# A change to a kernel

A Trainium2 kernel in Tile for eight cores. Each change is traced through the code before it is run; then its result is given, and at the end why.

## The inputs

From the reference program:

~~~python
kernel_name = 'mk_seq_preln_d1_jaxref_r8_923712'
_drawn_inputs = setup_float32
def setup_float32(seed: int=0):
    np.random.seed(seed)
    _w = jnp.asarray
    def _L0_attn_setup():
        import jax, jax.numpy as jnp
        import numpy as np
        D_MODEL = 128
        D_STATE = 16
        D_CONV = 4
        EXPAND = 2
        D_INNER = EXPAND * D_MODEL
        DT_RANK = (D_MODEL + 15) // 16
        BATCH = 2
        SEQLEN = 256
        key = jax.random.key(0)
        ks = jax.random.split(key, 8)
        s = lambda k, shape, scale: jax.random.normal(k, shape, dtype=jnp.float32) * scale
        return {'x': s(ks[0], (BATCH, SEQLEN, D_MODEL), 1.0), 'W_in': s(ks[1], (D_MODEL, 2 * D_INNER), D_MODEL ** (-0.5)), 'conv_w': s(ks[2], (D_INNER, 1, D_CONV), 0.3), 'conv_b': jnp.zeros((D_INNER,), dtype=jnp.float32), 'W_x': s(ks[3], (D_INNER, DT_RANK + 2 * D_STATE), D_INNER ** (-0.5)), 'W_dt': s(ks[4], (DT_RANK, D_INNER), 2.0 * DT_RANK ** (-0.5)), 'b_dt': s(ks[5], (D_INNER,), 0.1), 'A_log': jnp.log(jnp.tile(jnp.arange(1, D_STATE + 1, dtype=jnp.float32), (D_INNER, 1))), 'D': jnp.ones((D_INNER,), dtype=jnp.float32), 'W_out': s(ks[6], (D_INNER, D_MODEL), D_INNER ** (-0.5))}
    _L0_attn_in = _L0_attn_setup()
    def _L0_ffn_setup():
        import jax, jax.numpy as jnp
        import numpy as np
        B, T, C = (4, 256, 128)
        E, FF, TOPK = (8, 256, 2)
        key = jax.random.key(0)
        k1, k2, k3, k4 = jax.random.split(key, 4)
        s_in = 1.0 / np.sqrt(C)
        s_ff = 1.0 / np.sqrt(FF)
        return {'x': jax.random.normal(k1, (B, T, C), dtype=jnp.float32), 'gate_w': jax.random.normal(k2, (E, C), dtype=jnp.float32) * s_in, 'w1': jax.random.normal(k3, (E, FF, C), dtype=jnp.float32) * s_in, 'w2': jax.random.normal(k4, (E, C, FF), dtype=jnp.float32) * s_ff}
    _L0_ffn_in = _L0_ffn_setup()
    _d = {'L0_attn_x': _L0_attn_in['x'], 'L0_attn_W_in': _L0_attn_in['W_in'], 'L0_attn_conv_w': _L0_attn_in['conv_w'], 'L0_attn_conv_b': _L0_attn_in['conv_b'], 'L0_attn_W_x': _L0_attn_in['W_x'], 'L0_attn_W_dt': _L0_attn_in['W_dt'], 'L0_attn_b_dt': _L0_attn_in['b_dt'], 'L0_attn_A_log': _L0_attn_in['A_log'], 'L0_attn_D': _L0_attn_in['D'], 'L0_attn_W_out': _L0_attn_in['W_out'], 'L0_ffn_gate_w': _L0_ffn_in['gate_w'], 'L0_ffn_w1': _L0_ffn_in['w1'], 'L0_ffn_w2': _L0_ffn_in['w2']}
    _x0 = _d['L0_attn_x']
    _d['L0_attn_x'] = jax.random.normal(jax.random.fold_in(jax.random.key(0), 1), (32, 256, 128), dtype=_x0.dtype)
    del _x0
    return _d
def setup_float32(seed=0):
    import zlib
    import numpy as np
    out = dict(_drawn_inputs(seed))
    spreads = {'L0_attn_conv_b': (0.0, 0.1), 'L0_attn_D': (1.0, 0.2)}
    factors = {'L0_attn_b_dt': 3.332}
    for name, (base, spread) in spreads.items():
        noise = np.random.default_rng([zlib.crc32(name.encode()), seed]).standard_normal(out[name].shape)
        drawn = base * np.exp(spread * noise) if base else spread * noise
        out[name] = jnp.asarray(drawn.astype(out[name].dtype))
    for name, factor in factors.items():
        out[name] = (out[name] * factor).astype(out[name].dtype)
    return out
def setup_inputs():
    return {k: jnp.asarray(v).astype(jnp.bfloat16) for k, v in setup_float32(0).items()}
~~~

## The kernel

This version passes the check below.

~~~python
import concourse.bass as bass
import concourse.tile as tile
from concourse import mybir
from contextlib import ExitStack
F32 = mybir.dt.float32
BF = mybir.dt.bfloat16
AF = mybir.ActivationFunctionType
ALU = mybir.AluOpType
ET = mybir.EngineType
PSUM = bass.MemoryType.PSUM
NE = 8
NS = 16
UNITS = [(0, 1), (1, 1), (2, 1), (3, 1)]
def tok(ap, j):
    base = (j // 2) * 256
    return ap[:, base + j % 2:base + 256:2]
def input_shard_spec():
    return {"L0_attn_x": (("core_a", "core_b", "hbm"), None, None)}
def kernel(tc, ins, outs):
    nc = tc.nc
    out = outs[0]
    x_d = ins["L0_attn_x"]
    groups = [list(range(8))]
    nu = len(UNITS)
    with ExitStack() as es:
        cp = es.enter_context(tc.sbuf_pool(name="const", bufs=1))
        hp = es.enter_context(tc.sbuf_pool(name="head", bufs=2))
        wp = es.enter_context(tc.sbuf_pool(name="work", bufs=2))
        dp = es.enter_context(tc.tile_pool(name="dscr", bufs=1, space=bass.MemoryType.DRAM))
        pb = es.enter_context(tc.tile_pool(name="pb", bufs=3, space=PSUM))
        py = es.enter_context(tc.tile_pool(name="py", bufs=2, space=PSUM))
        pm = es.enter_context(tc.tile_pool(name="pm", bufs=3, space=PSUM))
        x_sb = {}
        for u, (s0, ns) in enumerate(UNITS):
            x_sb[u] = cp.tile([128, 2 * ns, 128], BF, name=f"x{u}")
        def load_x(u, eng):
            s0, ns = UNITS[u]
            eng.dma_start(out=x_sb[u][:].rearrange("p (s j) c -> p s (j c)", j=2),
                          in_=x_d[s0:s0 + ns, :, :].rearrange("s (p j) c -> p s (j c)", j=2))
        load_x(0, nc.sync)
        cw1 = cp.tile([1, 1024], BF, name="cw1")
        nc.scalar.dma_start(out=cw1[:], in_=ins["L0_attn_conv_w"][:, :, :].rearrange("d o k -> o (d k)"))
        w_in = cp.tile([128, 512], BF, name="w_in")
        nc.sync.dma_start(out=w_in[:], in_=ins["L0_attn_W_in"][:, :])
        a_log = cp.tile([128, 2, NS], BF, name="a_log")
        nc.scalar.dma_start(out=a_log[:], in_=ins["L0_attn_A_log"][:, :].rearrange("(j p) n -> p j n", p=128))
        smb = cp.tile([6, 128], BF, name="smb")
        for i, k in enumerate(["L0_attn_conv_b", "L0_attn_b_dt", "L0_attn_D"]):
            nc.sync.dma_start(out=smb[2 * i:2 * i + 2, :], in_=ins[k][:].rearrange("(j p) -> j p", p=128))
        load_x(1, nc.sync)
        w_x = cp.tile([128, 2, 40], BF, name="w_x")
        nc.sync.dma_start(out=w_x[:], in_=ins["L0_attn_W_x"][:, :].rearrange("(j p) n -> p j n", p=128))
        w_dt = cp.tile([8, 256], BF, name="w_dt")
        nc.sync.dma_start(out=w_dt[:], in_=ins["L0_attn_W_dt"][:, :])
        load_x(2, nc.sync)
        load_x(3, nc.sync)
        w_out = cp.tile([128, 2, 128], BF, name="w_out")
        gw = cp.tile([8, 128], BF, name="gw")
        w1 = cp.tile([128, NE, 2, 128], BF, name="w1")
        w2 = cp.tile([128, NE, 256], BF, name="w2")
        ones = cp.tile([128, 128], BF, name="ones")
        nc.vector.memset(ones[:], 1.0)
        ident = cp.tile([128, 128], BF, name="ident")
        nc.gpsimd.affine_select(out=ident[:], in_=ones[:], pattern=[[1, 128]], compare_op=ALU.is_equal,
                                fill=0.0, base=0, channel_multiplier=-1)
        mhalf = cp.tile([128, 4], F32, name="mhalf")
        nc.vector.memset(mhalf[:], -0.5)
        eps = cp.tile([128, 1], F32, name="eps")
        nc.vector.memset(eps[:], 1e-5)
        sm = cp.tile([128, 3, 2], F32, name="sm")
        negA = cp.tile([128, 2, NS], F32, name="negA")
        expA = cp.tile([128, 2, NS], F32, name="expA")
        wk = [cp.tile([128, 4, 128], BF, name=f"wk{i}") for i in range(2)]
        dD = cp.tile([128, 2, 128], BF, name="dD")
        wxT = cp.tile([8, 256], BF, name="wxT")
        wxd = cp.tile([128, 2, 256], BF, name="wxd")
        gT = cp.tile([128, 8], BF, name="gT")
        w1T = cp.tile([128, NE, 256], BF, name="w1T")
        w2T = cp.tile([128, NE, 2, 128], BF, name="w2T")
        def warm(n, w=128):
            ps = pm.tile([128, 128], F32, name="ps_w", tag="mm")
            for i in range(n):
                nc.tensor.matmul(ps[:, 0:w], lhsT=ones[:], rhs=ones[:, 0:w], start=True, stop=True)
        S = {}
        for u, (s0, ns) in enumerate(UNITS):
            S[u] = dict(ntt=2 * ns, T=256 * ns, ns=ns, s0=s0, G=2 // ns)
        clk = {"A": 0.0, "V": 0.0, "P": 0.0, "T": 0.0}
        def E(e, dur, dep=0.0):
            clk[e] = max(clk[e], dep) + dur
            return clk[e] + 0.1
        def vec(n, fast=False):
            return 0.068 + n * (0.00052 if fast else 0.00104)
        def act(n, ptr=False):
            return (0.145 if ptr else 0.055) + n * 0.00083
        def pe(n):
            return n * 0.0005
        def act_free(cost):
            if eptr[0] >= NSTEP or gcur[0] < 0:
                return clk["A"] + cost < clk["V"] + (0.6 if gcur[0] < NSTEP else 0.0)
            return eptr[0] - gcur[0] >= 7 and clk["A"] < clk["V"] + 1.0
        def copy(out_, in_, n, dep, force=None):
            if (act_free(act(n) - vec(n)) if force is None else force == "A"):
                nc.scalar.copy(out_, in_)
                return E("A", act(n), dep)
            nc.vector.tensor_copy(out_, in_)
            return E("V", vec(n), dep)
        def ln_stats(u, src, tag, on_act, dep):
            ntt = S[u]["ntt"]
            st = wp.tile([128, ntt, 6], F32, name="st", tag="st" + tag)
            mv = wp.tile([128, ntt, 2], F32, name="mv", tag="mv" + tag)
            for j in range(ntt):
                nc.vector.bn_stats(out=st[:, j, :], in_=src[:, j, :])
            for j in range(ntt):
                nc.vector.bn_aggr(out=mv[:, j, :], in_=st[:, j, :])
            t = E("V", 0.28 * ntt + 0.1, dep)
            rs = wp.tile([128, ntt], F32, name="rstd", tag="rstd" + tag)
            if on_act:
                nc.scalar.activation(out=rs[:], in_=mv[:, :, 1], func=AF.Ln, bias=eps[:])
                nc.scalar.activation(out=rs[:], in_=rs[:], func=AF.Exp, scale=-0.5)
            else:
                nc.vector.tensor_scalar(out=rs[:], in0=mv[:, :, 1], scalar1=1e-5, scalar2=None, op0=ALU.add)
                nc.gpsimd.tensor_tensor(out=rs[:], in0=rs[:], in1=mhalf[:, 0:ntt], op=ALU.pow)
                t = E("P", 1.0, E("V", 0.07))
            return mv, rs, t
        def ln_apply(u, src, dst, mv, rs, dep):
            ntt = S[u]["ntt"]
            for j in range(ntt):
                nc.vector.tensor_scalar(out=dst[:, j, :], in0=src[:, j, :], scalar1=mv[:, j, 0:1],
                                        scalar2=rs[:, j:j + 1], op0=ALU.subtract, op1=ALU.mult)
            return E("V", 0.22 * ntt, dep)
        def head_a(u):
            d = S[u]
            ntt, ns = d["ntt"], d["ns"]
            mv, rs, t = ln_stats(u, x_sb[u], "a", u == 0, 0.0)
            yield t
            xln = hp.tile([128, ntt, 128], BF, name="xln", tag="xln", bufs=2)
            t = ln_apply(u, x_sb[u], xln, mv, rs, t)
            yield t
            xT = hp.tile([128, ns, 260], BF, name=f"xT{u}", bufs=1)
            nc.gpsimd.memset(xT[:, :, 0:4], 0.0)
            ps = pm.tile([128, ns, 256], BF, name="ps_t", tag="mm")
            for j in range(ntt):
                nc.tensor.transpose(ps[:, j // 2, (j % 2) * 128:(j % 2) * 128 + 128], xln[:, j, :], ident[:])
            t = E("T", pe(128 * ntt), t)
            yield t
            nc.vector.tensor_copy(xT[:, :, 4:260].rearrange("p s (q j) -> p s j q", j=2), ps[:].rearrange("p s (j q) -> p s j q", j=2))
            d["xT"] = xT
            yield E("V", vec(256 * ns), t)
        def head_u(u):
            d = S[u]
            ntt, T, ns, xT = d["ntt"], d["T"], d["ns"], d["xT"]
            uu = d["u"] = hp.tile([128, 2, T], BF, name=f"uu{u}", bufs=1)
            for dt in range(2):
                ps = pm.tile([128, T], F32, name="ps_c", tag="mm")
                for k in range(4):
                    nc.tensor.matmul(ps[:].rearrange("p (s t) -> p s t", s=ns), lhsT=wk[dt][:, k, :],
                                     rhs=xT[:, :, 1 + k:257 + k], start=(k == 0), stop=(k == 3))
                t = E("T", pe(4 * T))
                nc.scalar.activation(out=uu[:, dt, :], in_=ps[:], func=AF.Silu, bias=sm[:, 0, dt:dt + 1])
                t = E("A", act(T, True), t)
                yield t
        def head_r(u):
            d = S[u]
            T, ns = d["T"], d["ns"]
            d["rs"] = hp.tile([128, 2, T], BF, name=f"rs{u}", bufs=1)
            for dt in range(2):
                ps = pm.tile([128, T], F32, name="ps_r", tag="mm")
                nc.tensor.matmul(ps[:].rearrange("p (s t) -> p s t", s=ns), lhsT=w_in[:, 256 + dt * 128:384 + dt * 128],
                                 rhs=d["xT"][:, :, 4:260], start=True, stop=True)
                nc.scalar.activation(out=d["rs"][:, dt, :], in_=ps[:], func=AF.Silu)
                t = E("A", act(T), E("T", pe(T)))
                yield 0.0
        def head_x(u):
            d = S[u]
            ntt, T, uu = d["ntt"], d["T"], d["u"]
            psb = pm.tile([128, ntt, NS], F32, name="ps_B", tag="mm")
            for j in range(ntt):
                for dt in range(2):
                    nc.tensor.matmul(psb[:, j, :], lhsT=tok(uu[:, dt, :], j), rhs=w_x[:, dt, 8:24],
                                     start=(dt == 0), stop=(dt == 1))
            t = E("T", 0.08 * ntt)
            ps = pm.tile([NS, T], F32, name="ps_x", tag="mm")
            for dt in range(2):
                nc.tensor.matmul(ps[:], lhsT=w_x[:, dt, 24:40], rhs=uu[:, dt, :], start=(dt == 0), stop=(dt == 1))
            t2 = E("T", pe(2 * T))
            yield t
            bt = d["bt"] = hp.tile([128, ntt, NS], BF, name=f"bt{u}", bufs=1)
            nc.vector.tensor_copy(bt[:], psb[:])
            E("V", 0.12, t)
            d["diag"] = hp.tile([128, ntt, NS, 128], BF, name=f"diag{u}", bufs=1)
            if u > 0:
                pool_q.append((u, diag_all(u, 4)))
            dbc = hp.tile([NS, T], BF, name=f"dbc{u}", bufs=1)
            t = copy(dbc[:], ps[:], T, t2, "V" if u == 0 else None)
            scr = dp.tile([NS, T], BF, name=f"scr{u}")
            nc.sync.dma_start(out=scr[:], in_=dbc[:])
            crep = d["crep"] = hp.tile([128, NS, T], BF, name=f"crep{u}", bufs=1)
            for q in range(4):
                nc.sync.dma_start(out=crep[:, 4 * q:4 * q + 4, :], in_=scr[4 * q:4 * q + 4, :].partition_broadcast(128))
            yield t
        def head_d(u):
            d = S[u]
            T, uu = d["T"], d["u"]
            dl = d["dl_"] = hp.tile([128, 2, T], BF, name=f"dl{u}", bufs=1)
            for dt in range(2):
                ps = pm.tile([128, T], F32, name="ps_d", tag="mm")
                for j in range(2):
                    nc.tensor.matmul(ps[:], lhsT=wxd[:, j, dt * 128:(dt + 1) * 128], rhs=uu[:, j, :], start=(j == 0), stop=(j == 1))
                nc.scalar.activation(out=dl[:, dt, :], in_=ps[:], func=AF.Softplus, bias=sm[:, 1, dt:dt + 1])
                t = E("A", act(T, True), E("T", pe(2 * T)))
                yield t
        def head_e(u):
            d = S[u]
            ntt, T, ns, dl = d["ntt"], d["T"], d["ns"], d["dl_"]
            du = hp.tile([128, 2, T], BF, name="du", tag="du", bufs=1)
            duT = d["duT"] = hp.tile([128, ntt, 256], BF, name=f"duT{u}", bufs=1)
            pst = pm.tile([128, ntt, 256], BF, name="ps_t2", tag="mm")
            for dt in range(2):
                if dt == 1 and u == 0:
                    warm(6)
                nc.vector.tensor_tensor(out=du[:, dt, :], in0=dl[:, dt, :], in1=d["u"][:, dt, :], op=ALU.mult)
                for j in range(ntt):
                    nc.tensor.transpose(pst[:, j, dt * 128:(dt + 1) * 128], tok(du[:, dt, :], j), ident[:])
            for s in range(ns):
                nc.vector.memset(dl[:, :, s * 256:s * 256 + 1], 1e30)
            d["dl"] = dl
            t = E("V", 2 * vec(T, True) + 0.05)
            d["t_dl"] = t
            t = E("T", pe(T * 2), t)
            yield t
            t = copy(duT[:], pst[:], 2 * T, t, "V" if u == 0 else None)
            d["t_duT"] = t
            d["yg"] = hp.tile([128, 2, T], BF, name=f"yg{u}", bufs=1)
            d["ready"] = True
            yield t
        def diag(u, n0, n1):
            d = S[u]
            for j in range(d["ntt"]):
                nc.gpsimd.affine_select(out=d["diag"][:, j, n0:n1, :], in_=d["bt"][:, j, n0:n1, None].to_broadcast([128, n1 - n0, 128]),
                                        pattern=[[0, n1 - n0], [1, 128]], compare_op=ALU.is_equal, fill=0.0, base=0,
                                        channel_multiplier=-1)
                d["t_diag"] = E("P", 0.1 + 0.122 * (n1 - n0))
                if j == d["ntt"] - 1:
                    d["ndiag"] = n1
                yield 0.0
        def diag_all(u, step):
            for n0 in range(0, NS, step):
                yield from diag(u, n0, n0 + step)
        STEPS = []
        for u in range(nu):
            for dt in range(2):
                for n in range(0, NS, S[u]["G"]):
                    STEPS.append((u, dt, n))
        NSTEP = len(STEPS)
        at_, bt_, ht_, yt = {}, {}, {}, {}
        hct = []
        ygq = []
        eptr = [0]
        def emit_exp():
            k = eptr[0]
            u, dt, n = STEPS[k]
            d = S[u]
            T, G = d["T"], d["G"]
            a = wp.tile([128, G, T], F32, name="a", tag="a", bufs=16)
            for i in range(G):
                nc.scalar.activation(out=a[:, i, :], in_=d["dl"][:, dt, :], func=AF.Exp, scale=negA[:, dt, n + i:n + i + 1])
            at_[k] = (a, E("A", G * (0.188 + 0.00083 * T), d["t_dl"]))
            eptr[0] += 1
        def emit_b(g):
            u, dt, n = STEPS[g]
            d = S[u]
            T, G = d["T"], d["G"]
            b = pb.tile([128, 512], F32, name="b", tag="b")
            for i in range(G):
                for j in range(d["ntt"]):
                    nc.tensor.matmul(tok(b[:, i * T:(i + 1) * T], j), lhsT=d["duT"][:, j, dt * 128:(dt + 1) * 128],
                                     rhs=d["diag"][:, j, n + i, :], start=True, stop=True)
            bt_[g] = (b, E("T", 0.25, max(d["t_duT"], d["t_diag"] if d["ndiag"] <= n + G else 0.0)))
        def emit_scan(g):
            h = wp.tile([128, 512], BF, name="h", tag="h", bufs=8)
            a, ta = at_.pop(g)
            b, tb = bt_.pop(g)
            nc.vector.tensor_tensor_scan(out=h[:], data0=a[:].rearrange("p g t -> p (g t)"), data1=b[:],
                                         initial=0.0, op0=ALU.mult, op1=ALU.add)
            ht_[g] = (h, E("V", 1.12, max(ta, tb)))
        def emit_hc(g):
            u, dt, n = STEPS[g]
            d = S[u]
            hc = wp.tile([128, 512], BF, name="hc", tag="hc", bufs=10)
            h, th = ht_.pop(g)
            if g < NSTEP - 3 and clk["P"] < clk["V"] + PLAG:
                eng = nc.gpsimd
                t = E("P", 1.11, th)
            else:
                eng = nc.vector
                t = E("V", 0.335, th)
            eng.tensor_tensor(out=hc[:], in0=h[:], in1=d["crep"][:, n:n + d["G"], :].rearrange("p g t -> p (g t)"), op=ALU.mult)
            hct.append((g, hc, t))
        def emit_y():
            g, hc, th = hct.pop(0)
            u, dt, n = STEPS[g]
            d = S[u]
            T, G = d["T"], d["G"]
            if n == 0:
                yt[(u, dt)] = py.tile([128, T], F32, name="y", tag="y")
            y = yt[(u, dt)]
            for i in range(G):
                nc.tensor.matmul(y[:], lhsT=ident[:], rhs=hc[:, i * T:(i + 1) * T], start=(n + i == 0), stop=False)
            t = E("T", pe(512), th)
            if n + G == NS:
                nc.tensor.matmul(y[:], lhsT=dD[:, dt, :], rhs=d["u"][:, dt, :], start=False, stop=True)
                t = E("T", pe(T))
                ygq.append((u, dt, t))
        def emit_yg():
            u, dt, t = ygq.pop(0)
            d = S[u]
            nc.vector.tensor_tensor(out=d["yg"][:, dt, :], in0=yt.pop((u, dt))[:], in1=d["rs"][:, dt, :], op=ALU.mult)
            t = E("V", vec(d["T"]), t)
            if dt == 1:
                tasks.append([t, mk_moe(u)])
        def tail_a(u):
            d = S[u]
            ntt, T = d["ntt"], d["T"]
            po = pm.tile([128, ntt, 128], F32, name="ps_o", tag="mm")
            for j in range(ntt):
                for dt in range(2):
                    nc.tensor.matmul(po[:, j, :], lhsT=tok(d["yg"][:, dt, :], j), rhs=w_out[:, dt, :],
                                     start=(dt == 0), stop=(dt == 1))
            t = E("T", pe(256 * ntt))
            yield t
            x1 = d["x1"] = hp.tile([128, ntt, 128], F32, name="x1")
            nc.vector.tensor_tensor(out=x1[:], in0=po[:], in1=x_sb[u][:], op=ALU.add)
            t = E("V", vec(128 * ntt), t)
            mv, rs, t = ln_stats(u, x1, "b", False, t)
            yield t
            xn = hp.tile([128, ntt, 128], BF, name="xn", tag="xln", bufs=2)
            t = ln_apply(u, x1, xn, mv, rs, t)
            yield t
            ps = pm.tile([128, T], BF, name="ps_t3", tag="mm")
            for j in range(ntt):
                nc.tensor.transpose(ps[:, j * 128:(j + 1) * 128], xn[:, j, :], ident[:])
            t = E("T", pe(T), t)
            yield t
            xnT = d["xnT"] = hp.tile([128, T], BF, name="xnT")
            t = copy(xnT[:], ps[:], T, t)
            yield t
            pr = pm.tile([128, ntt, NE], F32, name="ps_g", tag="mm")
            for j in range(ntt):
                nc.tensor.matmul(pr[:, j, :], lhsT=xnT[:, j * 128:(j + 1) * 128], rhs=gT[:], start=True, stop=True)
            d["pr"] = pr
            d["t_pr"] = E("T", 0.06 * ntt, t)
        def router(u):
            d = S[u]
            ntt = d["ntt"]
            sc = wp.tile([128, ntt, NE], F32, name="sc", tag="sc")
            nc.vector.tensor_copy(sc[:], d["pr"][:])
            mx = wp.tile([128, ntt, 8], F32, name="mx", tag="mx")
            rp = wp.tile([128, ntt, 8], F32, name="rp", tag="rp")
            for j in range(ntt):
                nc.vector.max(out=mx[:, j, :], in_=sc[:, j, :])
            ms = wp.tile([128, ntt], F32, name="ms", tag="ms")
            nc.vector.tensor_tensor(out=ms[:], in0=mx[:, :, 0], in1=mx[:, :, 1], op=ALU.add)
            ex = wp.tile([128, ntt, NE], F32, name="ex", tag="ex")
            nc.vector.scalar_tensor_tensor(out=ex[:], in0=ms[:, :, None].to_broadcast([128, ntt, NE]), scalar=-0.5, in1=sc[:],
                                           op0=ALU.mult, op1=ALU.add)
            nc.vector.memset(mx[:, :, 2:8], 3e38)
            d["t_ex"] = E("V", 0.4 + 0.1 * ntt, d["t_pr"])
            for j in range(ntt):
                nc.vector.match_replace(out=rp[:, j, :], in_to_replace=mx[:, j, :], in_values=sc[:, j, :], imm_value=-3e38)
            nc.vector.tensor_tensor(out=rp[:], in0=rp[:], in1=sc[:], op=ALU.not_equal)
            E("V", 0.1 + 0.15 * ntt)
            d.update(ex=ex, rp=rp)
        def gate_act(u):
            d = S[u]
            nc.scalar.activation(out=d["ex"][:], in_=d["ex"][:], func=AF.Tanh)
            d["t_ex"] = E("A", 0.2, d["t_ex"])
        def gate_fin(u):
            d = S[u]
            ex, rp = d["ex"], d["rp"]
            cw = d["cw"] = hp.tile([128, d["ntt"], NE], F32, name="cw")
            nc.vector.tensor_scalar(out=ex[:], in0=ex[:], scalar1=0.5, scalar2=0.5, op0=ALU.mult, op1=ALU.add)
            nc.vector.tensor_tensor(out=cw[:], in0=ex[:], in1=rp[:], op=ALU.mult)
            E("V", 0.25, d["t_ex"])
        def moe(u, free=False):
            d = S[u]
            ntt, T = d["ntt"], d["T"]
            ph, th = (pb, "b") if free else (pm, "mm")
            acc = py.tile([128, ntt, 128], F32, name="acc", tag="y")
            W = 2 if T == 256 else 1
            hs, pe_, ye, tt = {}, {}, {}, {}
            def up(k):
                hk = wp.tile([128, W, 2, T], BF, name="hs", tag="hs", bufs=3)
                for e in range(W * k, W * k + W):
                    hs[e] = hk[:, e - W * k, :, :]
                    for f in range(2):
                        if W == 1 or f == 0:
                            ps = ph.tile([128, W, T], F32, name="ps_h", tag=th)
                        nc.tensor.matmul(ps[:, f % W, :], lhsT=w1T[:, e, f * 128:(f + 1) * 128], rhs=d["xnT"][:], start=True, stop=True)
                        t = E("T", pe(T))
                        if W == 1:
                            nc.scalar.activation(out=hs[e][:, f, :], in_=ps[:, 0, :], func=AF.Silu)
                            tt[k] = E("A", act(T), t)
                    if W == 2:
                        nc.scalar.activation(out=hs[e], in_=ps[:], func=AF.Silu)
                        tt[k] = E("A", act(2 * T), t)
            def down(k):
                pe_[k] = pm.tile([128, ntt, W, 128], F32, name="ps_e", tag="mm")
                for w in range(W):
                    e = W * k + w
                    for j in range(ntt):
                        for f in range(2):
                            nc.tensor.matmul(pe_[k][:, j, w, :], lhsT=hs[e][:, f, j * 128:(j + 1) * 128], rhs=w2T[:, e, f, :],
                                             start=(f == 0), stop=(f == 1))
                    hs.pop(e)
                return E("T", pe(T * 2 * W), tt[k])
            def scale(k, t):
                ye[k] = wp.tile([128, ntt, W, 128], BF, name="ye", tag="ye", bufs=2)
                src = pe_.pop(k)
                if act_free(0.25 * ntt * W - 0.6):
                    for j in range(ntt):
                        for w in range(W):
                            nc.scalar.activation(out=ye[k][:, j, w, :], in_=src[:, j, w, :], func=AF.Copy, scale=d["cw"][:, j, W * k + w:W * k + w + 1])
                    return E("A", 0.25 * ntt * W, t)
                nc.vector.tensor_tensor(out=ye[k][:], in0=src[:], in1=d["cw"][:, :, W * k:W * k + W, None].to_broadcast([128, ntt, W, 128]), op=ALU.mult)
                return E("V", vec(512), t)
            K = NE // W
            up(0)
            router(u)
            gate_act(u)
            up(1)
            t = down(0)
            yield t
            gate_fin(u)
            for k in range(K):
                t = scale(k, t)
                if k + 2 < K:
                    up(k + 2)
                if k + 1 < K:
                    t2 = down(k + 1)
                yield max(t, t2) if k + 1 < K else t
                y_ = ye.pop(k)
                for w in range(W):
                    nc.tensor.matmul(acc[:], lhsT=ident[:], rhs=y_[:, :, w, :], start=(k == 0 and w == 0), stop=(k == K - 1 and w == W - 1))
                E("T", pe(512), t)
                if k + 1 < K:
                    t = t2
            ob = d["ob"] = hp.tile([128, ntt, 128], BF, name="ob")
            t = clk["T"] + 0.1
            yield t
            nc.vector.tensor_tensor(out=ob[:], in0=acc[:], in1=d["x1"][:], op=ALU.add)
            E("V", vec(128 * ntt), t)
        def send(u):
            d = S[u]
            ntt, ns, s0 = d["ntt"], d["ns"], d["s0"]
            ev = cp.tile([128, 8, ntt * 128], BF, name=f"ev{u}")
            ob = d["ob"]
            with tc.collective(replica_groups=groups, shared_outs=[ev[:]], sems=1) as cc:
                (rv,) = cc.sems
                cc.remote_dma_broadcast_einops(ev[:], ob[:].rearrange("p j c -> p (j c)"), remote_sem=rv, repeat="R p f -> S p R f")
                cc.wait_inc(rv, 16, acquire=[ev[:]])
            ov = out[:, :, :].rearrange("(r s) l c -> r s l c", r=8)
            for s in range(ns):
                nc.sync.dma_start(out=ov[:, s0 + s, :, :].rearrange("r (p j) c -> p r (j c)", j=2),
                                  in_=ev[:, :, s * 256:(s + 1) * 256])
        def setup_a():
            nc.scalar.preload_act_table_set("natural_log_exp_and_others")
        def setup_b():
            nc.scalar.activation(out=expA[:], in_=a_log[:], func=AF.Exp)
            nc.scalar.preload_act_table(AF.Silu)
        def setup_k():
            for dt in range(2):
                pc = pm.tile([128, 128, 4], F32, name="ps_cw", tag="mm")
                nc.tensor.matmul(pc[:].rearrange("p d k -> p (d k)"), lhsT=ones[0:1, :], rhs=cw1[:, dt * 512:(dt + 1) * 512], start=True, stop=True)
                nc.vector.tensor_tensor(out=wk[dt][:], in0=pc[:].rearrange("p d k -> p k d"), in1=w_in[:, None, dt * 128:(dt + 1) * 128].to_broadcast([128, 4, 128]), op=ALU.mult)
                yield 0.0
        def setup_s():
            pg = pm.tile([128, 6], BF, name="ps_sm", tag="mm")
            nc.tensor.transpose(pg[:], smb[:], ident[0:6, 0:6])
            nc.vector.tensor_copy(sm[:].rearrange("p i j -> p (i j)"), pg[:])
        def setup_x():
            pg = pm.tile([8, 256], BF, name="ps_wx", tag="mm")
            for j in range(2):
                nc.tensor.transpose(pg[:, j * 128:(j + 1) * 128], w_x[:, j, 0:8], ident[:])
            nc.vector.tensor_copy(wxT[:], pg[:])
            yield 0.0
            px = pm.tile([128, 2, 256], F32, name="ps_wxd", tag="mm")
            for j in range(2):
                nc.tensor.matmul(px[:, j, :], lhsT=wxT[:, j * 128:(j + 1) * 128], rhs=w_dt[:], start=True, stop=True)
            nc.vector.tensor_copy(wxd[:], px[:])
            yield 0.0
        def setup_c():
            nc.sync.dma_start(out=w_out[:], in_=ins["L0_attn_W_out"][:, :].rearrange("(j p) c -> p j c", p=128))
            nc.sync.dma_start(out=gw[:], in_=ins["L0_ffn_gate_w"][:, :])
            nc.sync.dma_start(out=w1[:], in_=ins["L0_ffn_w1"][:, :, :].rearrange("e (j p) c -> p e j c", p=128))
            nc.sync.dma_start(out=w2[:], in_=ins["L0_ffn_w2"][:, :, :].rearrange("e c f -> c e f"))
        def setup_w():
            pg = pm.tile([128, 8], BF, name="ps_gt", tag="mm")
            nc.tensor.transpose(pg[:], gw[:], ident[0:8, 0:8])
            nc.scalar.copy(gT[:], pg[:])
            E("A", 0.2)
            yield 0.0
            for q in range(4):
                ps = pm.tile([128, 2, 256], BF, name="ps_w1", tag="mm")
                for i in range(2):
                    for f in range(2):
                        nc.tensor.transpose(ps[:, i, f * 128:(f + 1) * 128], w1[:, 2 * q + i, f, :], ident[:])
                t = copy(w1T[:, 2 * q:2 * q + 2, :], ps[:], 512, E("T", pe(512)))
                yield t
            for q in range(4):
                ps = pm.tile([128, 2, 2, 128], BF, name="ps_w2", tag="mm")
                for i in range(2):
                    for f in range(2):
                        nc.tensor.transpose(ps[:, i, f, :], w2[:, 2 * q + i, f * 128:(f + 1) * 128], ident[:])
                t = copy(w2T[:, 2 * q:2 * q + 2, :, :], ps[:], 512, E("T", pe(512)))
                yield t
        def run(gn):
            for _ in gn:
                pass
        def table(*_):
            E("A", 1.283)
        def tail_warm(n):
            if gcur[0] >= NSTEP:
                warm(n)
        def mk_moe(u):
            last = u == nu - 1
            yield from tail_a(u)
            if u == 0:
                yield from head_a(2)
                yield from head_a(3)
            yield ("burst", 12 if u == 0 else 8)
            if u < nu - 2:
                nc.scalar.preload_act_table(AF.Silu)
                table()
            yield from moe(u, last)
            if u == 0:
                for v in (2, 3):
                    yield from head_u(v)
                    hx = head_x(v)
                    yield next(hx)
                    yield from head_r(v)
                    if v == 3:
                        table()
                    yield from hx
                yield from head_d(2)
                yield from head_d(3)
                table()
                yield "end"
                yield from head_e(2)
                yield from head_e(3)
            else:
                if u == 1:
                    table()
                yield "end"
            send(u)
        def mk_first():
            setup_c()
            yield from head_a(1)
            yield ("burst", 7)
            table()
            yield from head_r(0)
            yield from head_u(1)
            hx = head_x(1)
            yield next(hx)
            yield from head_r(1)
            table()
            yield from hx
            yield from head_d(1)
            table()
            yield "end"
            yield from head_e(1)
            while gcur[0] < 18:
                yield "wait"
            for t in setup_w():
                yield "wait"
        PLAG = 1.5
        burst = [None]
        silu_set = [False]
        gcur = [-1]
        tasks = []
        pool_q = []
        def advance(task):
            r = next(task[1], "done")
            if r == "done":
                tasks.remove(task)
                return False
            if r == "wait":
                task[0] = 0.0
                return False
            if r == "end":
                burst[0] = None
                r = 0.0
            if isinstance(r, tuple):
                task.append(r[1])
                r = 0.0
            task[0] = r
            return True
        def pump(task, now):
            while True:
                if len(task) > 2:
                    if burst[0] is None and (eptr[0] == NSTEP or eptr[0] - gcur[0] >= task[2] or "dl" not in S[STEPS[eptr[0]][0]]):
                        burst[0] = task
                        task.pop()
                    else:
                        return
                if task[0] > now:
                    return
                if not advance(task):
                    return
        def can_exp():
            return eptr[0] < NSTEP and "dl" in S[STEPS[eptr[0]][0]]
        with tc.manual_schedule(engines={ET.Activation, ET.PE, ET.DVE, ET.Pool}):
            warm(24)
            setup_a()
            ha = head_a(0)
            next(ha)
            setup_b()
            sk = setup_k()
            next(ha)
            next(sk)
            warm(8)
            next(ha)
            next(ha)
            run(sk)
            run(ha)
            setup_s()
            warm(4)
            run(head_u(0))
            run(setup_x())
            run(head_x(0))
            run(diag(0, 0, 2))
            warm(8)
            nc.vector.tensor_scalar(out=negA[:], in0=expA[:], scalar1=-1.0, scalar2=None, op0=ALU.mult)
            for dt in range(2):
                nc.vector.tensor_scalar(out=dD[:, dt, :], in0=ident[:], scalar1=sm[:, 2, dt:dt + 1], scalar2=None, op0=ALU.mult)
            run(head_d(0))
            warm(4)
            nc.scalar.preload_act_table(AF.Exp)
            run(head_e(0))
            warm(4)
            run(diag(0, 2, 4))
            for e in clk:
                clk[e] = 0.0
            S[0].update(t_dl=0.0, t_duT=0.0, t_diag=0.0, ndiag=4)
            pool_q.append((0, (x for n0 in range(4, 16, 2) for x in diag(0, n0, n0 + 2))))
            tasks.append([1.2, mk_first()])
            bptr = 0
            g = 0
            while g < NSTEP or ht_ or hct or ygq:
                gcur[0] = g
                now = clk["V"]
                if burst[0] is None:
                    while can_exp() and eptr[0] - g < 15 and (clk["A"] < now + 1.2 or eptr[0] <= g + 1):
                        emit_exp()
                if eptr[0] == NSTEP and not silu_set[0]:
                    silu_set[0] = True
                    nc.scalar.preload_act_table(AF.Silu)
                    table()
                for task in list(tasks):
                    pump(task, now)
                while pool_q and clk["P"] < now + 0.6:
                    if next(pool_q[0][1], "done") == "done":
                        pool_q.pop(0)
                while bptr < min(g + 3, NSTEP):
                    u, dt, n = STEPS[bptr]
                    if bptr > g and not S[u].get("ready"):
                        break
                    guard = 0
                    while not S[u].get("ready"):
                        for task in list(tasks):
                            pump(task, 1e9)
                        guard += 1
                        assert guard < 50
                    while S[u].get("ndiag", 0) < n + S[u]["G"]:
                        if next(pool_q[0][1], "done") == "done":
                            pool_q.pop(0)
                    emit_b(bptr)
                    bptr += 1
                if g < NSTEP:
                    while eptr[0] <= g:
                        emit_exp()
                    emit_scan(g)
                    if g - 1 >= 0:
                        emit_hc(g - 1)
                elif g - 1 in ht_:
                    emit_hc(g - 1)
                now = clk["V"]
                while hct and (hct[0][2] + 0.3 <= now or g >= NSTEP or len(hct) > 7):
                    emit_y()
                while ygq and (ygq[0][2] <= now or g >= NSTEP):
                    emit_yg()
                g += 1
            gcur[0] = NSTEP
            while tasks:
                task = min(tasks, key=lambda t: t[0])
                if len(task) > 2:
                    if burst[0] is None or burst[0] is task:
                        burst[0] = task
                        task.pop()
                    else:
                        task[0] = min(t[0] for t in tasks if t is not task) + 1e-3
                        continue
                advance(task)
~~~

## The check

Each version is built for the chip and then run in the instruction-level simulator with its race detector on. The run must end, and the outputs must be finite and agree with the reference within bounds. A version can fail by a data race, a semaphore race, a deadlock, NaN or inf, wrong values, a read of memory that it has not written, or a refusal by the build. The simulator fills memory that was never written with NaN and refuses most reads of bytes that still belong to an earlier tile. Tile gives a tile its slot at its first write; tiles of one tag take their slots in the order in which the code first writes them, while other ready work may be reordered; a deadlock over slots is found when the kernel is built.

## Change 1, to the kernel above

~~~diff
--- before.py
+++ after.py
@@ -45,12 +45,12 @@
         a_log = cp.tile([128, 2, NS], BF, name="a_log")
         nc.scalar.dma_start(out=a_log[:], in_=ins["L0_attn_A_log"][:, :].rearrange("(j p) n -> p j n", p=128))
         smb = cp.tile([6, 128], BF, name="smb")
+        w_x = cp.tile([128, 2, 40], BF, name="w_x")
+        w_dt = cp.tile([8, 256], BF, name="w_dt")
+        load_x(1, nc.sync)
         for i, k in enumerate(["L0_attn_conv_b", "L0_attn_b_dt", "L0_attn_D"]):
-            nc.sync.dma_start(out=smb[2 * i:2 * i + 2, :], in_=ins[k][:].rearrange("(j p) -> j p", p=128))
-        load_x(1, nc.sync)
-        w_x = cp.tile([128, 2, 40], BF, name="w_x")
+            nc.gpsimd.dma_start(out=smb[2 * i:2 * i + 2, :], in_=ins[k][:].rearrange("(j p) -> j p", p=128))
         nc.sync.dma_start(out=w_x[:], in_=ins["L0_attn_W_x"][:, :].rearrange("(j p) n -> p j n", p=128))
-        w_dt = cp.tile([8, 256], BF, name="w_dt")
         nc.sync.dma_start(out=w_dt[:], in_=ins["L0_attn_W_dt"][:, :])
         load_x(2, nc.sync)
         load_x(3, nc.sync)
@@ -278,6 +278,7 @@
             bt_[g] = (b, E("T", 0.25, max(d["t_duT"], d["t_diag"] if d["ndiag"] <= n + G else 0.0)))
         def emit_scan(g):
             h = wp.tile([128, 512], BF, name="h", tag="h", bufs=8)
+            print("SC", g, "V %.1f stall a %.1f b %.1f" % (clk["V"], at_[g][1] - clk["V"], bt_[g][1] - clk["V"]), "A %.1f P %.1f T %.1f" % (clk["A"], clk["P"], clk["T"]), "hct", len(hct), "eptr", eptr[0])
             a, ta = at_.pop(g)
             b, tb = bt_.pop(g)
             nc.vector.tensor_tensor_scan(out=h[:], data0=a[:].rearrange("p g t -> p (g t)"), data1=b[:],
@@ -524,38 +525,21 @@
         def mk_moe(u):
             last = u == nu - 1
             yield from tail_a(u)
-            if u == 0:
-                yield from head_a(2)
-                yield from head_a(3)
-            yield ("burst", 12 if u == 0 else 8)
+            while not done_w:
+                yield "wait"
+            yield ("burst", 8)
             if u < nu - 2:
                 nc.scalar.preload_act_table(AF.Silu)
                 table()
             yield from moe(u, last)
-            if u == 0:
-                for v in (2, 3):
-                    yield from head_u(v)
-                    hx = head_x(v)
-                    yield next(hx)
-                    yield from head_r(v)
-                    if v == 3:
-                        table()
-                    yield from hx
-                yield from head_d(2)
-                yield from head_d(3)
+            if u < nu - 2:
                 table()
-                yield "end"
-                yield from head_e(2)
-                yield from head_e(3)
-            else:
-                if u == 1:
-                    table()
-                yield "end"
+            yield "end"
             send(u)
+        done_w = []
         def mk_first():
             setup_c()
-            yield from head_a(1)
-            yield ("burst", 7)
+            yield ("burst", B1)
             table()
             yield from head_r(0)
             yield from head_u(1)
@@ -568,11 +552,32 @@
             table()
             yield "end"
             yield from head_e(1)
-            while gcur[0] < 18:
+            sw = setup_w()
+            yield next(sw)
+            for v in (2, 3):
+                if "xT" not in S[v]:
+                    yield from head_a(v)
+            yield ("burst", B2)
+            table()
+            for v in (2, 3):
+                yield from head_u(v)
+                hx = head_x(v)
+                yield next(hx)
+                yield from head_r(v)
+                if v == 3:
+                    table()
+                yield from hx
+            yield from head_d(2)
+            yield from head_d(3)
+            table()
+            yield "end"
+            yield from head_e(2)
+            yield from head_e(3)
+            for t in sw:
                 yield "wait"
-            for t in setup_w():
-                yield "wait"
+            done_w.append(1)
         PLAG = 1.5
+        B1, B2 = 5, 4
         burst = [None]
         silu_set = [False]
         gcur = [-1]
@@ -583,6 +588,7 @@
             if r == "done":
                 tasks.remove(task)
                 return False
+            print("DBG", gcur[0], eptr[0], {k: round(v, 1) for k, v in clk.items()}, task[1].__name__, r, [x.gi_frame.f_lineno for x in [task[1].gi_yieldfrom] if x is not None and x.gi_frame])
             if r == "wait":
                 task[0] = 0.0
                 return False
@@ -624,8 +630,17 @@
             run(ha)
             setup_s()
             warm(4)
-            run(head_u(0))
-            run(setup_x())
+            h1 = head_a(1)
+            hu = head_u(0)
+            next(hu)
+            next(h1)
+            next(hu)
+            sx = setup_x()
+            next(sx)
+            next(h1)
+            run(sx)
+            run(h1)
+            run(hu)
             run(head_x(0))
             run(diag(0, 0, 2))
             warm(8)
@@ -664,12 +679,14 @@
                     u, dt, n = STEPS[bptr]
                     if bptr > g and not S[u].get("ready"):
                         break
-                    guard = 0
                     while not S[u].get("ready"):
-                        for task in list(tasks):
-                            pump(task, 1e9)
-                        guard += 1
-                        assert guard < 50
+                        cand = [t for t in tasks if len(t) == 2 or burst[0] is None]
+                        task = min(cand, key=lambda t: t[0])
+                        if len(task) > 2:
+                            burst[0] = task
+                            task.pop()
+                        if not advance(task):
+                            task[0] = max(t[0] for t in tasks) + 1e-3
                     while S[u].get("ndiag", 0) < n + S[u]["G"]:
                         if next(pool_q[0][1], "done") == "done":
                             pool_q.pop(0)
~~~

### Trace

1. Hunks in order.
 - Loads: `smb` moves from `nc.sync` to `nc.gpsimd.dma_start`; `w_x`, `w_dt` are created earlier; `load_x(1)` is earlier.
 - `emit_scan`: a `print`.
 - `mk_moe`: loses the heads of units 2 and 3; gains `while not done_w: yield "wait"`.
 - `mk_first`: loses `head_a(1)`; gains first step of `setup_w`, heads 2 and 3, the rest of `setup_w`, then `done_w.append(1)`.
 - `B1, B2 = 5, 4`; a `print` in `advance`.
 - Preamble: `head_a(1)`, `head_u(0)`, `setup_x` interleaved.
 - Forced-ready loop: picks the earliest task. Tags touched: `mm` (3 PSUM slots), `xln` (2), `x1`, `xnT` (2), `y` (2).

2. Loads. Three 2-row copies without cast or transpose, from the GpSimd queue. The Trainium skill's DMA page allows plain copies there. The tile `smb[2*i:2*i+2, :]` is written in full by i=0..2 before `setup_s` transposes it, and Tile draws that dependency. Every moved name is still assigned before use. Closed.

3. Prints. `at_[g][1]` and `bt_[g][1]` are read before the two `pop` calls, after `while eptr[0] <= g: emit_exp()` and the `emit_b` loop; both exist. `task[1].gi_yieldfrom` belongs to a generator, and the inner objects are generators with `gi_frame`. The "done" case returns earlier. Closed.

4. Preamble. `next(hu)` writes `uu0` dt 0; `next(h1)` does statistics and the pow on Pool (`mhalf` set earlier); `next(hu)` dt 1; `next(sx)` fills `wxT`; `next(h1)` writes the second `xln` slot; `run(sx)` fills `wxd`; `run(h1)` transposes and fills `xT1`. Each `mm` tile gets its reader before the next yield, except `ps_t` inside `run(h1)`, which has it at once. `w_x` and `w_dt` are read after their DMAs. `xT1` exists before `head_r(1)`. Closed.

5. Names. `done_w`, `B1`, `B2` are bound in the enclosing function before any task runs. `S[v]` has no `xT` for v=2,3, so `head_a` runs for both. Closed.

6. Are weights written before their reads? `gT` comes from the first `next(sw)`, after `head_e(1)`. Unit 1 is first scanned at g=16 and the forced loop requires `ready` there. `mk_moe(0)` cannot exist before the y of step 15, about g=17 or later; `mk_first` stands first in `tasks`, and `tail_a` needs about five further yields before its `gT` matmul. `w1T` and `w2T` are first read in `moe`, behind `done_w`, which follows the last `sw` trip. Closed by `while not done_w`.

7. First burst by hand. An exp step costs 0.80, a scan 1.12. g=0: eptr 2, V=2.0. g=1: eptr 5. g=2: 6. g=3: 7. g=4: 9, lead 5, so B1 fires. Head work on A reaches about 11.0 by g=8. At g=9 `while eptr[0] <= g` issues the exp inside the burst; it reads `dl0`, present. "end" falls near g=10 and `head_e(1)` sets ready near g=11, before 16. `rs0` is emitted at g=4, before the first `emit_yg`. Closed.

8. Forced loop. At g=32, `mk_moe(0)` may sit at "wait" with time 0.0. It is picked, `advance` returns False, and its time becomes max+1e-3; `mk_first` is then the minimum and advances. No moe task can hold the burst, since all wait on `done_w`, appended only after heads 2 and 3. `max` over an empty list would need `mk_first` removed before ready, which its order excludes. Can the final loop spin on a "wait" at 0.0? Ready for unit 3 is reached by g=48 at latest, and eight `sw` trips follow at one per g, so `mk_first` ends well before 64. Closed.

9. `mm` slots. `pr(0)` now stays live from `tail_a(0)` to `router(0)`, while `mk_first` runs `head_x(2)`: `psb` and `ps_x` are live, making three, and `head_r` asks for a fourth. PE stops at `ps_r`. The reader of `psb` is `nc.vector.tensor_copy(bt[:], psb[:])`, emitted in that same pump after two `yield 0.0`. DVE work ahead of it consists of scans up to g-1 and ops whose PE producers were emitted earlier. So DVE reaches it and frees a slot; `ps_r` dt 0 proceeds, its Silu frees it, dt 1 follows. A `dbc` copy on Activation behind those Silus also completes. No cycle. Later, `pr(0)`, `pr(1)` and one transient of `setup_w` make three. During `moe(0)`, `scale(k)` frees `pe_k` before `up(k+2)`, so `pr(1)`, `po(2)` and one transient make three. Closed, slots coming from a free pool.

10. `x1` has two slots, and `x1(0)` lives until `in1=d["x1"][:]` at the end of `moe(0)`. `x1(2)` is written on DVE in `tail_a(2)`. Does that write precede the `ob` add of unit 0 in DVE order? If it did, DVE would wait on itself. Estimate: sw step g≈12, two `head_a` at about 4 to 5 g each, B2 burst at g≈20–22, about 8.4 of A work, "end" g≈28–30, both `head_e` by 32–34, eight waits, `done_w` at g≈40–43. V gains the head and copy work, so lead is 8 or more by then and the burst starts at once. `moe(0)` takes about 7 steps: `ob` at g≈47–50. Step 47's hc is emitted at g=48, its y near 49–50, the task near 50, and `x1(2)` near 51–52. The order holds, with a margin of one to four steps; `mk_moe(0)` is also pumped ahead of `mk_moe(2)`. `xnT` follows the same order, with more slack.

11. `x1(3)` against `x1(1)`: `moe(1)` can take the burst near g=51–57 (lead 8 or eptr=64) and ends near 58–64; `tail_a(3)` starts only after the y of step 63, past g=64. Order likely holds.

12. `y` slots: the burst is exclusive, so one `acc` shares two slots with the y tiles. A new y may wait for `emit_yg`, which follows on DVE within the scans whose b is already issued (up to g+2). `xln`: `head_a` and `tail_a(0)` hold at most one each. `du` with one slot: `head_e(2)` emits its transposes before `head_e(3)` writes. Closed.

13. Weighing. No uninitialised read or race shows. The riskiest item is `x1(2)` against the late `moe(0)`, whose failure would be a slot deadlock at the build; the hand count keeps `ob(0)` first, with a thin margin. The forecast is a pass, with deadlock as the main alternative.

Verdict before the run: it passes the check (chance of passing: 64 in 100).

### Result

The version passed the check.

## Why change 1 passed

A near version read memory that it had not written, or went out of bounds:

~~~text
concourse.bass_interp.WorkerFailure: Worker process crashed during simulation: 1 (exit code 1), 2 (exit code 1), 3 (exit code 1), 4 (exit code 1), 5 (exit code 1), 6 (exit code 1), 7 (exit code 1), 8 (exit code 1)
Worker 1 raised RuntimeError: Attempt to read data for sbuf tensor gT_156 (id: 32) accessed memory that's uninitialized
(The other workers' errors are in this exception's `raised`, and on stderr.)
~~~

From that version to this one (the hunks that bear on the fault; 4 others are left out):

~~~diff
--- before.py
+++ after.py
@@ -552,8 +553,10 @@
             yield "end"
             yield from head_e(1)
+            sw = setup_w()
+            yield next(sw)
             for v in (2, 3):
                 if "xT" not in S[v]:
                     yield from head_a(v)
-            yield ("burst", 4)
+            yield ("burst", B2)
             table()
             for v in (2, 3):
@@ -571,8 +574,9 @@
             yield from head_e(2)
             yield from head_e(3)
-            for t in setup_w():
+            for t in sw:
                 yield "wait"
             done_w.append(1)
         PLAG = 1.5
+        B1, B2 = 5, 4
         burst = [None]
         silu_set = [False]
~~~

The easiest place to break was the gate weight `gT`. `tail_a(0)` reads it as `rhs=gT[:]`, and `tail_a` runs before `while not done_w`, so that wait guards `w1T` and `w2T` but not `gT`.

What keeps it right is `sw = setup_w()` with `yield next(sw)` directly after `head_e(1)`: the first step of `setup_w` emits `nc.scalar.copy(gT[:], pg[:])`. Unit 1 must be ready by g=16, the first step that uses it. The task `mk_moe(0)` is appended only after step 15's y, so at the end of g=16 at the earliest. It then passes five yields (output projection, statistics, apply, transposes, copy) before the gate matmul, while `mk_first` stands ahead of it in `tasks`.

The near version ran all of `setup_w` as `for t in setup_w():` after `head_e(3)`, behind the burst and the heads of units 2 and 3, while `tail_a(0)` could go on. Its message names an uninitialised read of `gT_156`; that gate matmul is the only read of `gT` in the printed code.

The deciding rule comes from the code and the message: Tile draws a dependency on a write already emitted, so a read emitted before its first write finds unwritten memory.

On a chip. No chip run of this version is shown, and a pass in the simulator leaves that open.

The trace in hindsight. Step 6 decided it: it separates `gT`, held only by emission order, from `w1T` and `w2T`, held by `done_w`, and its five yields recount correctly. Its closing words, "Closed by `while not done_w`", are too wide: that wait holds `w1T` and `w2T`, while `gT` rests on the order of the yields. Recounted and right: exp step 0.80, eptr 2, 5, 6, 7, 9 for g=0 to 4, and eight remaining `sw` trips.

Steps 10 and 11 rested on estimated times, with a thin margin in step 10 and the order only judged likely in step 11; the pass settles that no slot deadlock over `x1` was found in this build, but not the margins given. Step 13 ranked `x1(2)` as the riskiest item, whereas the near version's run shows that `gT` was where this design broke.

To carry over. When weight preparation is moved inside interleaved generator tasks, check for each prepared tile that every write which fills the part read is emitted before that read in every other task, held there by the order of the yields or by a gate such as `done_w` before that read.
